# A change to a kernel

A Trainium2 kernel in raw Bass. Each change is traced through the code before it is run; then its result is given, and at the end why.

## The inputs

From the reference program:

~~~python
kernel_name = 'mk_flamingo_gated_d2_seqx_r4_7fe27d'
~~~

The reference program's inputs, by name, type and shape:

~~~text
x: float32 [32, 100, 256]
ctx_1024: float32 [32, 361, 256]
g_xattn: float32 [2]
g_ffn: float32 [2]
L0_xattn_Q_weight: float32 [256, 256]
L0_xattn_K_weight: float32 [256, 256]
L0_xattn_V_weight: float32 [256, 256]
L0_xattn_Q_A: float32 [16, 256]
L0_xattn_Q_B: float32 [256, 16]
L0_xattn_K_A: float32 [16, 256]
L0_xattn_K_B: float32 [256, 16]
L0_xattn_V_A: float32 [16, 256]
L0_xattn_V_B: float32 [256, 16]
L0_xattn_O_weight: float32 [256, 256]
L0_ffn_gate_w: float32 [8, 256]
L0_ffn_gate_b: float32 [8]
L0_ffn_w1: float32 [8, 1024, 256]
L0_ffn_b1: float32 [8, 1024]
L0_ffn_w2: float32 [8, 256, 1024]
L0_ffn_b2: float32 [8, 256]
L1_ffn_w1: float32 [1024, 256]
L1_ffn_b1: float32 [1024]
L1_ffn_w2: float32 [256, 1024]
L1_ffn_b2: float32 [256]
L1_ffn_gamma: float32 [256]
L1_ffn_beta: float32 [256]
~~~

## The kernel

This version passes the check below. Parts that the changes do not touch are left out, as marked.

~~~python
from contextlib import ExitStack
import concourse.bass as bass
from concourse import mybir
F32 = mybir.dt.float32
BF16 = mybir.dt.bfloat16
I32 = mybir.dt.int32
U32 = mybir.dt.uint32
ALU = mybir.AluOpType
ACT = mybir.ActivationFunctionType
AX = mybir.AxisListType.X
P = 128
B, S, D = 32, 100, 256
SK = 361
R = 16
E, HID = 8, 1024
KC = D // P
HC = HID // P
# ... lines 18 to 20 left out
NT = NTOK // P
SLOTS = 32
# ... lines 23 to 27 left out
CTX = KC * SK + 3 * D
RING = 5
RING3 = 8
CTX_LOADS = [len(range(r, B, RING)) if r < RING else 0 for r in range(RING3)]
QR = 4 * P
TR = 8 * S
# ... lines 34 to 36 left out
def first_batch(t):
    return P * t // S
def last_batch(t):
    return (P * t + P - 1) // S
def last_tile(b):
    return (S * b + S - 1) // P
# ... lines 43 to 49 stand in the diff
def flamingo_kernel(nc, x, xT_in, ctx_pack, small, w_qk, w_vo, low, gate, w1m, b1m, w2m, b2m, w1l, b1l, w2l, b2l, gamma, beta, out):
    rows_dram = nc.dram_tensor("token_rows", [NTOK, ROW], F32, kind="Internal").ap()
    rows_by_tile = rows_dram.rearrange("(t p) c -> p t c", p=P)
    y_dram = nc.dram_tensor("slot_outputs", [SLOTS * P, D], F32, kind="Internal").ap()
    stat_dram = nc.dram_tensor("token_scales", [NT, P], F32, kind="Internal").ap()
    stat_by_batch = stat_dram.rearrange("t p -> (t p)").rearrange("(b s) -> b s", s=S)
    out_rows = out.rearrange("b s d -> (b s) d")
    with ExitStack() as stack:
        def sb(name, shape, dt=F32):
            return stack.enter_context(nc.sbuf_tensor(name, shape, dt))
        def sem(name):
            return stack.enter_context(nc.semaphore(name))
        def sems(name, n):
            return [sem(f"{name}{i}") for i in range(n)]
        X = sb("X", [P, NT, ROW])
        W1A = sb("W1A", [P, E * KC * HID])
        W2A = sb("W2A", [P, E * HC * D])
        W1 = W1A[:, :].rearrange("p (e k h) -> p e k h", e=E, k=KC)
        W2 = W2A[:, :].rearrange("p (e c d) -> p e c d", e=E, c=HC)
        WK = sb("WK", [P, 4608])
        def view(base, at, *shape, dt=F32):
            n = 1
            for d in shape:
                n *= d
            words = n if dt == F32 else n // 2
            v = base[:, at:at + words]
            if dt != F32:
                v = v.bitcast(dt)
            if len(shape) == 2:
                v = v.rearrange("p (a b) -> p a b", a=shape[0])
            if len(shape) == 3:
                v = v.rearrange("p (a b c) -> p a b c", a=shape[0], b=shape[1])
            return v
# ... lines 83 to 87 left out
        gT = sb("gT", [P, KC, E])
        og = sb("og", [P, KC, E])
        qsum = sb("qsum", [P, KC])
# ... lines 91 to 97 stand in the diff
        iota_row = sb("iota_row", [P, P])
        iota_b = sb("iota_b", [P, P], BF16)
        part_no = sb("part_no", [P, 1])
        tile_no = sb("tile_no", [P, NT, SLOTS], BF16)
# ... lines 102 to 104 left out
        tg = sb("tg", [P, 4])
# ... lines 106 to 116 left out
        rs1 = sb("rs1", [P, NT])
# ... lines 118 to 138 left out
        expert_of = sb("expert_of", [1, SLOTS], I32)
        last_of = sb("last_of", [1, SLOTS], I32)
        id_b = sb("id_b", [P, SLOTS])
        tok_u = sb("tok_u", [P, SLOTS], U32)
        idx_c = sb("idx_c", [P, 2], U32)
        mv3, mv4 = sb("mv3", [P, NT, 2]), sb("mv4", [P, NT, 2])
        ve3, ve4 = sb("ve3", [P, NT]), sb("ve4", [P, NT])
        rs3, rs4 = sb("rs3", [P, NT]), sb("rs4", [P, NT])
        nb3 = sb("nb3", [P, NT])
# ... lines 148 to 155 stand in the diff
        tT = view(WK, 2616, KC, TR + S)
        raw_q, raw_k, raw_v, raw_o, wo_nat, eff_q, eff_k, eff_v = [
            view(W1A, 4 * EW + i * KC * D, KC, D) for i in range(8)]
        raw_qk = W1A[:, 4 * EW:4 * EW + 2 * KC * D]
        raw_vo = W1A[:, 4 * EW + 2 * KC * D:4 * EW + 5 * KC * D]
        low_sb = W1A[0:R, 3 * EW:3 * EW + 6 * D].rearrange("p (i h d) -> p i h d", i=3, h=2)
        raw_w1 = view(W1A, 6 * EW, KC * HID)
        raw_w2 = view(W1A, 7 * EW, HC * D)
        M, NG8 = view(MN, 0, KC, D), view(MN, KC * D, KC, D + E)
        place = view(WK, 0, NT, P, dt=BF16)
        carry = view(WK, 1600, NT, 2 * SLOTS, dt=BF16)
        cum, cex, acc = [view(WK, 2400 + i * E * NT, E * NT) for i in range(3)]
        le = view(WK, 2400 + 3 * E * NT, SLOTS, E)
        xs = view(WK, 0, 2, ROW)
        xsw = view(WK, 520, D)
        xsT = view(WK, 776, KC, P)
        w1s = [view(WK, 1032, HID), view(MN, 0, HID)]
# ... lines 173 to 178 stand in the diff
            n = 1
            for d in shape:
                n *= d
            v = view(W2A, at[0], *shape, dt=dt)
            at[0] += (n if dt == F32 else n // 2) + 7 & ~7
            return v
        yg = work3(2, D)
        xn3 = work3(D)
        xn3T = work3(KC, QR + P)
        s1T = [work3(3, S), work3(3, S)]
        oT = work3(KC, TR + S)
        h0 = work3(2, D)
        xq = work3(D)
        xqT = work3(KC, P, dt=BF16)
        hb = work3(HID)
        hg = work3(2, HID)
# ... lines 195 to 205 stand in the diff
            return PS[:, i, 0:n]
        def halves(i, w):
            return PS[:, i, 0:KC * w].rearrange("p (k n) -> p k n", k=KC)
        consts_set, ones_set = sem("consts_set"), sem("ones_set")
        pool_seq = sem("pool_seq")
        qk_in, vo_in, low_in, b2_in = sem("qk_in"), sem("vo_in"), sem("low_in"), sem("b2_in")
        small_in = sem("small_in")
        lraw_in = sem("lraw_in")
        x_in, xT_arr = sems("x_in", 3), sems("xT_arr", 3)
        ctx_in = sems("ctx_in", RING3)
        b1_in, expert_in, expert_ready = sem("b1_in"), sems("expert_in", E // 2), sem("expert_ready")
        low_done, qsum_done, qmean_ready, effq_done, effk_done, effv_done = sem("low_done"), sem("qsum_done"), sem("qmean_ready"), sem("effq_done"), sem("effk_done"), sem("effv_done")
        prod_done, mn_ready = sem("prod_done"), sem("mn_ready")
        gate_seq, gate_t, gT_ready, og_done, og_ready = sem("gate_seq"), sem("gate_t"), sem("gT_ready"), sem("og_done"), sem("og_ready")
        tanh_done = sem("tanh_done")
        wsum_ready, wsum_done, wround_done = sem("wsum_ready"), sem("wsum_done"), sem("wround_done")
        dve_w, quant_done, b2_scaled = sem("dve_w"), sem("quant_done"), sem("b2_scaled")
        stat1_seq, mv1_ready, ve1_done, rstd1_ready = sem("stat1_seq"), sem("mv1_ready"), sem("ve1_done"), sem("rstd1_ready")
        flip_done, rowst_ready, rowst_stored, rowsb_in, back_done, rsb_ready = sem("flip_done"), sem("rowst_ready"), sem("rowst_stored"), sem("rowsb_in"), sem("back_done"), sem("rsb_ready")
        q_done, q_ready, s_done = sem("q_done"), sem("q_ready"), sem("s_done")
        max_seq, bias_ready, exp_done, rinv_done, norm_done = sem("max_seq"), sem("bias_ready"), sem("exp_done"), sem("rinv_done"), sem("norm_done")
        t2_done, pT_ready, tt_done, tT_ready, o_done, res_done = sem("t2_done"), sem("pT_ready"), sem("tt_done"), sem("tT_ready"), sem("o_done"), sem("res_done")
        stat2_seq, mv2_ready, ve2_done, rstd2_ready, logit_done = sem("stat2_seq"), sem("mv2_ready"), sem("ve2_done"), sem("rstd2_ready"), sem("logit_done")
        rexp_done, route_seq, route_done, rows_stored = sem("rexp_done"), sem("route_seq"), sem("route_done"), sem("rows_stored")
        count_done, plan_seq, slots_ready, place_ready, inv_done, tok_ready = sem("count_done"), sem("plan_seq"), sem("slots_ready"), sem("place_ready"), sem("inv_done"), sem("tok_ready")
        idx_set, xs_in = sem("idx_set"), sems("xs_in", 2)
        xsw_ready, x_done, xsT_ready = sem("xsw_ready"), sem("x_done"), sem("xsT_ready")
        w1_ready = sem("w1_ready")
        h0_done, h1_done, hT0_ready, hT1_ready, b1_ready = sem("h0_done"), sem("h1_done"), sem("hT0_ready"), sem("hT1_ready"), sem("b1_ready")
        y_done, y_ready, y_stored = sem("y_done"), sem("y_ready"), sems("y_stored", 2)
        bc_in, gb2_seq = sem("bc_in"), sem("gb2_seq")
        yg_in = sems("yg_in", 2)
        x2_ready, stat3_seq, mv3_ready, ve3_done, rstd3_ready, nb3_ready = sem("x2_ready"), sem("stat3_seq"), sem("mv3_ready"), sem("ve3_done"), sem("rstd3_ready"), sem("nb3_ready")
        xn3_ready, t31_done, xn3T_ready = sem("xn3_ready"), sem("t31_done"), sem("xn3T_ready")
        s1_done, s1T_ready, oT_done, oT_ready, tB_done = sem("s1_done"), sem("s1T_ready"), sem("oT_done"), sem("oT_ready"), sem("tB_done")
        x3_ready, stat4_seq, mv4_ready, ve4_done, rstd4_ready = sem("x3_ready"), sem("stat4_seq"), sem("mv4_ready"), sem("ve4_done"), sem("rstd4_ready")
        h0a_done, h0b_done, amx_done, q1_done, q2_done = sem("h0a_done"), sem("h0b_done"), sem("amx_done"), sem("q1_done"), sem("q2_done")
        amh_done, h1s_done, h2s_done = sem("amh_done"), sem("h1s_done"), sem("h2s_done")
        xb_ready, inv1_ready, inv2_ready = sem("xb_ready"), sem("inv1_ready"), sem("inv2_ready")
        xq_ready, tq_done, xqT_ready, f1_done, hb_ready, gelu_done = sem("xq_ready"), sem("tq_done"), sem("xqT_ready"), sem("f1_done"), sem("hb_ready"), sem("gelu_done")
        hq_ready, th_done, hqT_ready, f2_done, out_ready = sem("hq_ready"), sem("th_done"), sem("hqT_ready"), sem("f2_done"), sem("out_ready")
        out_stored = sems("out_stored", 2)
        carrier = {mybir.EngineType.DVE: sem("dve_carrier"), mybir.EngineType.PE: sem("pe_carrier"),
                   mybir.EngineType.Pool: sem("pool_carrier"), mybir.EngineType.Activation: sem("act_carrier")}
        def ge(eng, s, v):
            if not (isinstance(v, int) and v <= 0):
                eng.wait_ge(s, v)
# ... lines 253 to 256 left out
        def behind(g, j, lag, unroll, total):
            q, r = divmod(j - lag, unroll)
            g = g + q
            if isinstance(g, int) and not 0 <= g < total // unroll:
                return None
            return unroll * g + r, g, r
        def steps(eng, step, unroll, total, ends=1):
            for g in range(ends):
                for j in range(unroll):
                    step(g, j)
            with eng.Fori(ends, total // unroll) as g:
                for j in range(unroll):
                    step(g, j)
            for g in range(total // unroll, total // unroll + ends):
                for j in range(unroll):
                    step(g, j)
# ... lines 273 to 280 left out
        def _(sp):
            def load_x(n):
                t0, t1 = STATS[n][0:2]
                sp.dma_start(X[:, t0:t1, :], x[:, t0:t1, :]).then_inc(x_in[n], 16)
            def load_xT(n):
                t0, t1 = STATS[n][0:2]
                sp.dma_start(xT[:, t0:t1, :, :], xT_in[:, t0:t1, :, :]).then_inc(xT_arr[n], 16)
            def load_ctx(b):
                sp.dma_start(ring1[b % RING], ctx_pack[b]).then_inc(ctx_in[b % RING], 16)
            def load_w1(e):
                sp.dma_start(W1A[:, e * EW:(e + 1) * EW], w1m[:, e * EW:(e + 1) * EW]).then_inc(expert_in[e // 2], 16)
            def load_w2(e):
                sp.dma_start(W2A[:, e * EW:(e + 1) * EW], w2m[:, e * EW:(e + 1) * EW]).then_inc(expert_in[e // 2], 16)
            def store_rows(g):
                ge(sp, route_done, g + 1)
                sp.dma_start(rows_by_tile[:, U * g:U * g + U, :], X[:, U * g:U * g + U, :]).then_inc(rows_stored, 16)
            sp.dma_start(raw_qk, w_qk).then_inc(qk_in, 16)
            load_x(0)
            load_xT(0)
            load_ctx(0)
            load_x(1)
# ... lines 302 to 368 stand in the diff
                    if (b - RING3 + 1) * S // P + 1 == step:
                        load_ctx3(b)
                if (t := tile_at(step, 7)) is not None:
                    ge(sp, out_ready, t + 1)
                    sp.dma_start(out_rows[P * t:P * t + P, :], osb[:, t % 2, :]).then_inc(out_stored[t % 2], 16)
            for s, n in zip(out_stored, ((NT + 1) // 2, NT // 2)):
                sp.wait_ge(s, 16 * n)
            for s in y_stored:
                sp.wait_ge(s, 16 * SLOTS // 2)
            sp.wait_ge(rows_stored, 16 * NG)
        @block.gpsimd
# ... lines 380 to 391 stand in the diff
            gp.memset(ones_f[:, :], 1.0).then_inc(consts_set, 1)
            gp.memset(nmagic[:, :], -MAGIC).then_inc(consts_set, 1)
            gp.memset(pmagic[:, :], MAGIC).then_inc(consts_set, 1)
            gp.memset(zeros[:, :], 0.0).then_inc(consts_set, 1)
            gp.iota(iota_row[:, :], [[1, P]], base=0, channel_multiplier=0,
                    allow_small_or_imprecise_dtypes=True).then_inc(consts_set, 1)
            gp.iota(iota_b[:, :], [[1, P]], base=0, channel_multiplier=0,
# ... lines 399 to 401 left out
            gp.iota(rev[:, :], [[-1, E]], base=E, channel_multiplier=0,
                    allow_small_or_imprecise_dtypes=True).then_inc(consts_set, 1)
            pool.wait_ge(consts_set, 12)
            def rstd1(n):
                t0, t1 = STATS[n][0:2]
                pool.wait_ge(mv1_ready, t1)
                gp.tensor_tensor(ve1[:, t0:t1], mv1[:, t0:t1, 1], eps_t[:, 0:1].broadcast_to([P, t1 - t0]), ALU.add).then_inc(ve1_done, 1)
                pool.wait_ge(ve1_done, n + 1)
# ... lines 410 to 423 stand in the diff
                    pool.wait_ge(mv2_ready, t + 1)
                    gp.tensor_tensor(ve2[:, t:t + 1], X[:, t, D + 1:D + 2], eps_t[:, :], ALU.add).then_inc(ve2_done, 1)
# ... lines 426 to 434 stand in the diff
            def gather_rows(g, j):
                if it := behind(g, j, 0, 2, SLOTS):
                    s, _, r = it
                    ge(pool, xsw_ready, s - 1)
                    gp.tensor_copy(idx_c[:, r:r + 1], tok_u[:, bass.ds(s, 1)]).then_inc(idx_set, 1)
                    ge_alone(pool, idx_set, s + 1)
                    gp.indirect_dma_start(xs[:, r, :], None, rows_dram,
                                          bass.IndirectOffsetOnAxis(idx_c[:, r:r + 1], 0)).then_inc(xs_in[r], 16)
            steps(pool, gather_rows, 2, SLOTS)
            for s in y_stored:
                pool.wait_ge(s, 16 * SLOTS // 2)
            for step in range(STEPS3):
                if (t := tile_at(step, 8)) is not None:
                    pool.wait_ge(q1_done, t + 1)
                    gp.tensor_scalar(inv1[:, t:t + 1], amx[:, t, 1:2], wdq[:, 0:1], 1.0, ALU.mult, ALU.mult).then_inc(inv1_ready, 1)
                if (t := tile_at(step, 2)) is not None:
                    pool.wait_ge(yg_in[t % 2], 16 * (t // 2 + 1))
                    gp.tensor_tensor(X[:, t, 0:D], X[:, t, 0:D], yg[:, t % 2, :], ALU.add).then_inc(x2_ready, 1)
                if (t := tile_at(step, 7)) is not None:
                    pool.wait_ge(mv4_ready, t + 1)
                    gp.tensor_scalar(ve4[:, t:t + 1], mv4[:, t, 1:2], 1.0 + EPS, EPS * EPS, ALU.mult, ALU.add).then_inc(ve4_done, 1)
                    pool.wait_ge(ve4_done, t + 1)
                    gp.tensor_tensor(rs4[:, t:t + 1], ve4[:, t:t + 1], nhalf[:, :], ALU.pow).then_inc(rstd4_ready, 1)
                if (t := tile_at(step, 3)) is not None:
                    pool.wait_ge(rstd3_ready, t + 1)
                    gp.tensor_scalar(nb3[:, t:t + 1], rs3[:, t:t + 1], mv3[:, t, 0:1], -1.0, ALU.mult, ALU.mult).then_inc(nb3_ready, 1)
                if (t := tile_at(step, 10)) is not None:
                    if t == 0:
                        pool.wait_ge(gb2_seq, 1)
                    pool.wait_ge(h0a_done, t + 1)
                    gp.tensor_tensor(X[:, t, 0:D], X[:, t, 0:D], gb2_bc, ALU.add).then_inc(xb_ready, 1)
                if (t := tile_at(step, 9)) is not None:
                    pool.wait_ge(h1s_done, t + 1)
                    gp.tensor_scalar(inv2[:, t:t + 1], amh[:, t, 1:2], wdq[:, 1:2], 1.0, ALU.mult, ALU.mult).then_inc(inv2_ready, 1)
                if (t := tile_at(step, 0)) is not None:
                    ge(pool, x2_ready, t - 1)
                    gp.indirect_dma_start(yg[:, t % 2, :], None, y_dram,
                                          bass.IndirectOffsetOnAxis(pos_u[:, t:t + 1], 0)).then_inc(yg_in[t % 2], 16)
                if (t := tile_at(step, 2)) is not None:
                    pool.wait_ge(mv3_ready, t + 1)
                    gp.tensor_tensor(ve3[:, t:t + 1], mv3[:, t, 1:2], eps_t[:, :], ALU.add).then_inc(ve3_done, 1)
                    pool.wait_ge(ve3_done, t + 1)
                    gp.tensor_tensor(rs3[:, t:t + 1], ve3[:, t:t + 1], nhalf[:, :], ALU.pow).then_inc(rstd3_ready, 1)
        @block.tensor
        def _(pe):
            mm = nc.tensor.matmul
# ... lines 481 to 485 left out
            for i, bk in enumerate((0, 1, 7)):
                for f in range(KC):
                    last = mm(PS[:, bk, f * D:(f + 1) * D], low_sb[:, i, 1, f * P:(f + 1) * P], low_sb[:, i, 0, :],
                              start=(f == 0), stop=(f == KC - 1), skip_group_check=True)
                last.then_inc(low_done, 1)
            pe.wait_ge(effk_done, 1)
            pe.wait_ge(effq_done, KC)
            for c in range(KC):
                for f in range(KC):
                    last = mm(bank(4 + c, D), eff_q[:, f, c * P:(c + 1) * P], eff_k[:, f, :], start=(f == 0), stop=(f == KC - 1))
            last.then_inc(prod_done, 1)
            pe.wait_ge(consts_set, 12)
# ... lines 498 to 517 stand in the diff
                pe.wait_ge(xT_arr[[n for n in range(3) if t < STATS[n][1]][0]], 16)
                ge(pe, q_ready, t)
                for c in range(KC):
                    for k in range(KC):
                        last = mm(PS[:, 0, c * P:(c + 1) * P], M[:, k, c * P:(c + 1) * P], xT[:, t, k, :], start=(k == 0), stop=(k == KC - 1))
                last.then_inc(q_done, 1)
            def scores(b):
                pe.wait_ge(q_ready, last_tile(b) + 1)
                pe.wait_ge(ctx_in[b % RING], 16 * (b // RING + 1))
                ge(pe, exp_done, b - 1)
                at0 = S * b % QR
# ... lines 529 to 539 left out
            def weigh_rows(b):
# ... lines 541 to 544 left out
                for c in range(KC):
                    for k, (k0, kn) in enumerate(KEYS):
                        at0 = KC * SK + k * D + c * P
                        last = mm(PS[:, 4, c * S:(c + 1) * S], ring1[b % RING][0:kn, at0:at0 + P], pT[0:kn, b % 2, k, :], start=(k == 0), stop=(k == 2))
                last.then_inc(tt_done, 1)
            def project(t):
# ... lines 551 to 555 left out
                bk, at0 = OB[t % 2], P * t % TR
                for k in range(KC):
                    mm(PS[:, bk, 0:D + E], tT[:, k, at0:at0 + P], NG8[:, k, :], start=(k == 0), stop=(k == KC - 1), skip_group_check=True)
                for k in range(KC):
# ... lines 560 to 565 stand in the diff
                for k in range(KC):
# ... lines 567 to 578 stand in the diff
                    for c in range(KC):
                        for f in range(KC):
                            mm(PS[:, 4 + c, 0:D], eff_v[:, f, c * P:(c + 1) * P], raw_o[:, f, :], start=(f == 0), stop=(f == KC - 1))
                        for f in range(KC):
                            last = mm(PS[:, 4 + c, D:D + E], eff_v[:, f, c * P:(c + 1) * P], og[:, f, :], start=(f == 0), stop=(f == KC - 1))
                    last.then_inc(prod_done, 1)
                if 0 <= i - 1 < B:
                    flip_probs(i - 1)
                if (t := STARTS_AT.get(i + 1)) is not None:
                    q_tile(t)
                if (t := ENDS_AT.get(i - 2)) is not None:
# ... lines 590 to 597 stand in the diff
                    mm(PS[:, 1, 0:2 * QC], ones_f[:, :], wstat[:, :], start=True, stop=True).then_inc(wsum_done, 1)
            pe.wait_ge(route_done, NG)
# ... lines 600 to 602 left out
            mm(PS[:, 1, 0:E * NT], ones_b[:, :], oh, start=True, stop=True).then_inc(count_done, 1)
            mm(PS[:, 0, 0:E * NT], tri[:, :], oh, start=True, stop=True).then_inc(count_done, 1)
# ... lines 605 to 617 left out
            def step2(g, j):
                if it := behind(g, j, 1, 2, SLOTS):
                    s, _, r = it
# ... lines 621 to 636 left out
                if it := behind(g, j, 0, 2, SLOTS):
                    s, _, r = it
                    ge(pe, xsw_ready, s + 1)
                    transposes(5, xsw, P, KC).then_inc(x_done, 1)
                if it := behind(g, j, 1, 2, SLOTS):
                    s, _, r = it
# ... lines 643 to 658 left out
            def scores3(b):
                pe.wait_ge(xn3T_ready, last_tile(b) + 1)
                pe.wait_ge(ctx_in[b % RING3], 16 * (CTX_LOADS[b % RING3] + b // RING3 + 1))
                ge(pe, s1T_ready, b)
                at0 = S * b % QR
# ... lines 664 to 668 left out
            def weigh_rows3(b):
                pe.wait_ge(s1T_ready, b + 1)
                ge(pe, oT_ready, b)
                for c in range(KC):
                    for k, (k0, kn) in enumerate(KEYS):
                        at0 = KC * SK + k * D + c * P
# ... lines 675 to 681 left out
            for step in range(STEPS3):
# ... lines 683 to 688 left out
                if (t := tile_at(step, 4)) is not None:
                    pe.wait_ge(xqT_ready, t + 1)
                    ge(pe, hb_ready, t)
                    for half in range(2):
                        for k in range(KC):
                            last = mm(PS[:, 4 + half, :], xqT[:, k, :], w1q[:, k, half * 512:(half + 1) * 512],
# ... lines 695 to 698 left out
                if (t := tile_at(step, 2)) is not None:
                    pe.wait_ge(oT_ready, last_batch(t) + 1)
                    ge(pe, x3_ready, t)
# ... lines 702 to 714 stand in the diff
                if (t := tile_at(step, 3)) is not None:
                    pe.wait_ge(xq_ready, t + 1)
# ... lines 717 to 727 left out
        def _(act):
# ... lines 729 to 735 left out
            act.dma_start(small_bc[:, :], small.partition_broadcast(P)).then_inc(small_in, 16)
# ... lines 737 to 740 left out
            nc.scalar.activation(tg[:, :], small_bc[:, 0:4], ACT.Tanh).then_inc(tanh_done, 1)
            act.wait_ge(prod_done, 1)
# ... lines 743 to 746 left out
            def qT_copy(t):
# ... lines 748 to 750 left out
                at0 = P * t % QR
                if at0 == 0 and t > 0:
                    copy(qT[:, :, QR:QR + P], halves(0, P))
                copy(qT[:, :, at0:at0 + P], halves(0, P)).then_inc(q_ready, 1)
# ... lines 755 to 764 left out
            def tT_copy(b):
                act.wait_ge(tt_done, b + 1)
                if b >= 8:
                    act.wait_ge(o_done, last_tile(b - 8) + 1)
                at0 = S * b % TR
                if at0 == 0 and b > 0:
                    copy(tT[:, :, TR:TR + S], halves(4, S))
                copy(tT[:, :, at0:at0 + S], halves(4, S)).then_inc(tT_ready, 1)
# ... lines 773 to 775 left out
            for i in range(STEPS1):
# ... lines 777 to 782 left out
                if i == 0:
                    act.wait_ge(prod_done, 2)
                    for c in range(KC):
                        nc.scalar.activation(NG8[:, c, :], bank(4 + c, D + E), ACT.Identity, scale=tg[:, 0:1]).then_inc(mn_ready, 1)
                if i in ROUTE_STEP:
                    act.wait_ge(route_seq, LINKS * ROUTE_STEP.index(i) + 2)
# ... lines 789 to 802 left out
                if 0 <= i - 1 < B:
                    tT_copy(i - 1)
            for g in (NG - 2, NG - 1):
# ... lines 806 to 811 stand in the diff
                    ge(act, h0_done, s + 1)
                    for c in range(HC // 2):
                        last = nc.scalar.activation(hT[:, c, :], PS[:, 0, c * P:(c + 1) * P], ACT.Relu, bias=b1s[:, r, c:c + 1])
                    last.then_inc(hT0_ready, 1)
                if it := behind(g, j, 0, 2, SLOTS):
                    ge(act, x_done, it[0] + 1)
                    copy(flat(xsT[:, :, :]), bank(5, D)).then_inc(xsT_ready, 1)
            steps(act, step2, 2, SLOTS)
            def s1T_copy(b):
# ... lines 821 to 823 left out
                copy(s1T[b % 2][0:TAIL, 2, :], PS[0:TAIL, 1, 2 * S:3 * S], scale=1.0 / S).then_inc(s1T_ready, 1)
            def oT_copy(b):
                act.wait_ge(oT_done, b + 1)
                if b >= 8:
                    act.wait_ge(tB_done, last_tile(b - 8) + 1)
                at0 = S * b % TR
                if at0 == 0 and b > 0:
                    copy(oT[:, :, TR:TR + S], halves(2, S))
                copy(oT[:, :, at0:at0 + S], halves(2, S)).then_inc(oT_ready, 1)
# ... lines 833 to 837 left out
            for step in range(STEPS3):
                if (t := tile_at(step, 1)) is not None:
# ... lines 840 to 842 left out
                    at0 = P * t % QR
                    if at0 == 0 and t > 0:
                        copy(xn3T[:, :, QR:QR + P], halves(0, P))
                    copy(xn3T[:, :, at0:at0 + P], halves(0, P)).then_inc(xn3T_ready, 1)
# ... lines 847 to 880 left out
        def _(dve):
# ... lines 882 to 888 left out
            dve.wait_ge(low_done, 1)
# ... lines 890 to 893 left out
            v.tensor_scalar(qmean[:, :], qsum[:, :], -1.0 / D, None, ALU.mult).then_inc(qmean_ready, 1)
            dve.wait_ge(low_done, 2)
            v.tensor_tensor(flat(eff_k[:, :, :]), PS[:, 1, :], flat(raw_k[:, :, :]), ALU.add).then_inc(effk_done, 1)
            def stats1(n, tiles):
                dve.wait_ge(x_in[n], 16)
                for t in tiles:
                    v.bn_stats(st[:, t % 2, :], X[:, t, 0:D]).then_inc(stat1_seq, 1)
                    dve.wait_ge(stat1_seq, t + 1)
# ... lines 902 to 909 stand in the diff
                dve.wait_ge(back_done, n + 1)
                v.tensor_copy(rsb[0:S, b0:b1], PS[0:S, 1, 0:b1 - b0]).then_inc(rsb_ready, 1)
            stats1(0, range(*STATS[0][0:2]))
            dve.wait_ge(small_in, 16 * 2)
            v.tensor_reduce(gsum[:, 0:1], gate_sb[:, :], AX, ALU.add).then_inc(gate_seq, 1)
            dve.wait_ge(gate_seq, 1)
# ... lines 916 to 922 stand in the diff
            def bc(ap, n_):
                return ap.unsqueeze(2).broadcast_to([ap.shape[0], ap.shape[1], n_])
            def route(g, piece):
# ... lines 926 to 984 left out
                else:
                    v.tensor_tensor(X[:, mine, D + 1], w_tab[:, mine], rs2[:, mine], ALU.mult).then_inc(route_done, 1)
# ... lines 987 to 995 left out
            def weight_means():
# ... lines 997 to 999 left out
                v.tensor_scalar(wmean[:, :], wmean[:, :], 1.0 / (HID * D), EPS, ALU.mult, ALU.max).then_inc(dve_w, 1)
# ... lines 1001 to 1003 left out
                v.tensor_tensor(wdq[:, 1:2], wmean[:, 1:2], tg[:, 3:4], ALU.mult).then_inc(dve_w, 1)
# ... lines 1005 to 1009 left out
            def weight_clamp(w):
                dve.wait_ge(dve_w, 4 + QC * (w + 1))
# ... lines 1012 to 1039 stand in the diff
                    weight_ints(i - QUANT_ROUND - 1)
                if i in (QUANT_ROUND + 9, QUANT_ROUND + 10):
                    weight_clamp(i - QUANT_ROUND - 9)
                if i == QUANT_ROUND + 12:
                    dve.wait_ge(b2_in, 16)
                    v.tensor_scalar(flat(b2_bc[:, :, :]), flat(b2_bc[:, :, :]), tg[:, 2:3], None, ALU.mult).then_inc(b2_scaled, 1)
                route_slot(i, 1)
                if i < B:
                    dve.wait_ge(exp_done, i + 1)
# ... lines 1049 to 1054 stand in the diff
                    v.tensor_tensor(X[:, t, 0:D], PS[:, OB[t % 2], 0:D], X[:, t, 0:D], ALU.add).then_inc(res_done, 1)
                route_slot(i, 3)
                if (t := ENDS_AT.get(i - 2)) is not None:
# ... lines 1058 to 1113 left out
            v.scalar_tensor_tensor(tok_u[:, :], id_b[:, :], float(P), PS[:, 2, 0:SLOTS], ALU.mult, ALU.add).then_inc(tok_ready, 1)
# ... lines 1115 to 1117 left out
            def step2(g, j):
                now, before = behind(g, j, 0, 2, SLOTS), behind(g, j, 1, 2, SLOTS)
                if now:
# ... lines 1121 to 1123 left out
                    v.tensor_scalar(xsw, xs[:, r, 0:D], xs[:, r, D:D + 1], xs[:, r, D + 1:ROW], ALU.subtract, ALU.mult).then_inc(xsw_ready, 1)
# ... lines 1125 to 1131 left out
                if before:
                    s, _, r = before
# ... lines 1134 to 1142 left out
                if before:
                    s, sg, r = before
                    e = dve.value_load(expert_of[0:1, bass.ds(s, 1)], min_val=0, max_val=E - 1)
                    ge(dve, y_stored[r], 16 * sg)
# ... lines 1147 to 1154 stand in the diff
                    v.reciprocal(amh[:, t, 2:3], amh[:, t, 1:2]).then_inc(h2s_done, 1)
                if (t := tile_at(step, 5)) is not None:
                    dve.wait_ge(rstd4_ready, t + 1)
                    dve.wait_ge(h0a_done, t + 1)
                    v.scalar_tensor_tensor(h0[:, t % 2, :], h0[:, t % 2, :], rs4[:, t:t + 1], beta_bc,
                                           ALU.mult, ALU.add).then_inc(h0b_done, 1)
# ... lines 1161 to 1165 left out
                if (t := tile_at(step, 8)) is not None:
# ... lines 1167 to 1170 left out
                    v.scalar_tensor_tensor(osb[:, t % 2, :], PS[:, 3, 0:D], inv2[:, t:t + 1], X[:, t, 0:D],
                                           ALU.mult, ALU.add).then_inc(out_ready, 1)
                if (t := tile_at(step, 5)) is not None:
                    dve.wait_ge(h0b_done, t + 1)
                    v.tensor_reduce(amx[:, t, 0:1], h0[:, t % 2, :], AX, ALU.max, apply_absolute_value=True).then_inc(amx_done, 1)
# ... lines 1176 to 1181 stand in the diff
                if (t := tile_at(step, 5)) is not None:
                    dve.wait_ge(amx_done, t + 1)
                    v.tensor_scalar(amx[:, t, 1:2], amx[:, t, 0:1], EPS, 1.0 / 127, ALU.max, ALU.mult).then_inc(q1_done, 1)
                if (t := tile_at(step, 4)) is not None:
                    dve.wait_ge(tB_done, t + 1)
                    v.scalar_tensor_tensor(X[:, t, 0:D], PS[:, 3, 0:D], tg[:, 1:2], X[:, t, 0:D], ALU.mult, ALU.add).then_inc(x3_ready, 1)
# ... lines 1188 to 1198 left out
                if (t := tile_at(step, 6)) is not None:
                    dve.wait_ge(amh_done, t + 1)
                    v.tensor_scalar(amh[:, t, 1:2], amh[:, t, 0:1], EPS, 1.0 / 127, ALU.max, ALU.mult).then_inc(h1s_done, 1)
                if (t := tile_at(step, 4)) is not None:
                    dve.wait_ge(mv4_ready, t + 1)
                    ge(dve, xq_ready, t - 1)
                    v.scalar_tensor_tensor(h0[:, t % 2, :], X[:, t, 0:D], mv4[:, t, 0:1], gamma_bc,
                                           ALU.subtract, ALU.mult).then_inc(h0a_done, 1)
# ... lines 1207 to 1250 left out
~~~

## The check

Each version is built for the chip and then run in the instruction-level simulator with its race detector on. The run must end, and the outputs must be finite and agree with the reference within bounds. A version can fail by a data race, a semaphore race, a deadlock, NaN or inf, wrong values, a read of memory that it has not written, or a refusal by the build. The simulator fills memory that was never written with NaN and refuses most reads of bytes that still belong to an earlier tile. The race detector takes semaphore waits and drains, with what follows from them, as order. Queue order serves between TensorE's matmuls and transposes, except in the row-tile case below; on another engine it does not order a compute instruction's write after an earlier compute instruction's read, whatever the distance. It also counts as data races, when nothing orders them, two engines on one PSUM bank and 32-partition quadrant, reads included; two matmuls from different row tiles of one tiling mode into one bank and quadrant; and two Pool instructions in which different Q7 cores both read or both write the same 16 partitions, the cores being counted from each operand's start partition. A wait on an engine's compute instruction covers its earlier compute instructions. Most reads of SBUF or PSUM bytes last written under another tensor's name are refused, padding included.

## Change 1, to the kernel above

~~~diff
--- before.py
+++ after.py
@@ -43,7 +43,8 @@
 STARTS_AT = {first_batch(t): t for t in range(NT)}
 ENDS_AT = {last_batch(t): t for t in range(NT)}
 STATS = [(0, 4, 0, 5), (4, 12, 5, 15), (12, NT, 15, B)]
-STAT_STEP = [None, 3, 12]
+FLIP_STEP = [None, 1, 9]
+BACK_STEP = [None, 4, 13]
 ROUTE_STEP = [last_batch(U * g + U - 1) + 3 for g in range(NG)]
 STEPS1 = B + 3
 QUANT_ABS, QUANT_MEAN, QUANT_ROUND = 7, 15, 17
@@ -91,7 +92,8 @@
         qmean = sb("qmean", [P, KC])
         b1_tab = sb("b1_tab", [P, E, HC])
         b2_bc = sb("b2_bc", [P, E, D])
-        ident = sb("ident", [P, P])
+        band = sb("band", [P, 3 * P])
+        ident = band[:, P:2 * P]
         tri = sb("tri", [P, P], BF16)
         ones_b = sb("ones_b", [P, P], BF16)
         ones_f = sb("ones_f", [P, P])
@@ -148,8 +150,9 @@
         amh, amx = sb("amh", [P, NT, 3]), sb("amx", [P, NT, 3])
         inv1, inv2 = sb("inv1", [P, NT]), sb("inv2", [P, NT])
         EW = KC * HID
-        ring1 = [W2A[:, EW + r * CTX:EW + (r + 1) * CTX] for r in range(RING)]
-        xT = view(W2A, EW + RING * CTX, NT, KC, P)
+        ring1 = [W2A[:, 2 * EW + r * CTX:2 * EW + (r + 1) * CTX] for r in range(3)]
+        ring1 += [W1A[:, e * EW:e * EW + CTX] for e in (2, 3)]
+        xT = view(W2A, 2 * EW + 3 * CTX, NT, KC, P)
         qT = view(WK, 0, KC, QR + P)
         probs = view(WK, 1280, 2, SK)
         pT = view(WK, 2016, 2, 3, S)
@@ -173,6 +176,7 @@
         hT = view(WK, 2056, HC, P)
         ysb = view(WK, 3080, 2, D)
         b1s = view(WK, 3592, 2, HC)
+        gamma_bc, beta_bc, gb2_bc = [view(WK, 3616 + i * D, D) for i in range(3)]
         ring3 = [W1A[:, r * CTX:(r + 1) * CTX] for r in range(RING3)]
         at = [0]
         def work3(*shape, dt=F32):
@@ -195,11 +199,7 @@
         hq = work3(HID)
         hqT = work3(HC, P, dt=BF16)
         osb = work3(2, D)
-        gamma_bc = work3(D)
-        beta_bc = work3(D)
         b1_bc = work3(HID)
-        b2raw_bc = work3(D)
-        gb2_bc = work3(D)
         PS = stack.enter_context(nc.psum_tensor("PS", [P, 8, 512], F32))
         SB, OB = (2, 6), (5, 7)
         def bank(i, n):
@@ -302,67 +302,59 @@
             sp.dma_start(raw_vo, w_vo).then_inc(vo_in, 16)
             load_ctx(1)
             load_ctx(2)
+            load_x(2)
+            load_ctx(3)
+            sp.wait_ge(low_done, 3)
+            load_ctx(4)
             load_xT(1)
-            load_ctx(3)
-            load_ctx(4)
-            load_x(2)
             for b in range(RING, B):
                 ge(sp, tt_done, b - RING + 1)
                 load_ctx(b)
-                if b == 5:
+                if b == 6:
                     load_xT(2)
-                if b == 6:
+                if b == 7:
                     sp.dma_start(raw_w1, w1l).then_inc(lraw_in, 16)
-                if b == 7:
+                if b == 8:
                     sp.dma_start(raw_w2, w2l).then_inc(lraw_in, 16)
-                if b == 9:
+                if b == 11:
                     load_w1(0)
-                if b == 11:
+                if b == 14:
+                    load_w2(0)
+                if b == 17:
                     load_w1(1)
-                if b == 13:
-                    load_w1(2)
-                if b == 15:
-                    sp.wait_ge(prod_done, 2)
-                    load_w1(3)
                 if b == 18:
                     store_rows(0)
+                if b == 20:
+                    load_w2(1)
                 if b == 22:
                     sp.dma_start(b1_tab[:, :, :], b1m).then_inc(b1_in, 16)
                     sp.dma_start(b2_bc[:, :, :], b2m.partition_broadcast(P)).then_inc(b2_in, 16)
                 if b == 24:
                     store_rows(1)
-                if b == 25:
-                    load_w2(0)
                 if b == 31:
                     store_rows(2)
-            sp.wait_ge(tt_done, B)
-            load_w2(1)
-            load_w2(2)
-            sp.wait_ge(o_done, NT)
-            load_w2(3)
             sp.wait_ge(quant_done, 2)
-            for e in range(4, E):
+            for s in xs_in:
+                sp.wait_ge(s, 16)
+            for e in range(2, E):
                 load_w1(e)
                 load_w2(e)
+            for v, src in ((gamma_bc, gamma), (beta_bc, beta), (gb2_bc, b2l)):
+                sp.dma_start(v, src.partition_broadcast(P)).then_inc(bc_in, 16)
             for e in range(0, E, 2):
                 sp.wait_ge(expert_in[e // 2], 64)
                 sp.sem_inc(expert_ready, 2)
-            def store_y(g, j):
-                if it := behind(g, j, 1, 2, SLOTS):
-                    s, _, r = it
-                    ge(sp, y_ready, s + 1)
-                    sp.dma_start(y_dram[bass.ds(s * P, P), :], ysb[:, r, :]).then_inc(y_stored[r], 16)
-            steps(sp, store_y, 2, SLOTS)
             def load_ctx3(b):
                 ge(sp, oT_done, b - RING3 + 1)
                 sp.dma_start(ring3[b % RING3], ctx_pack[b]).then_inc(ctx_in[b % RING3], 16)
             sp.wait_ge(h1_done, SLOTS)
-            for b in range(4):
-                load_ctx3(b)
+            load_ctx3(0)
+            load_ctx3(1)
+            for s in yg_in:
+                sp.wait_ge(s, 16)
             sp.wait_ge(y_done, SLOTS)
-            for v, src in ((gamma_bc, gamma), (beta_bc, beta), (b1_bc, b1l), (b2raw_bc, b2l)):
-                sp.dma_start(v, src.partition_broadcast(P)).then_inc(bc_in, 16)
-            for b in range(4, RING3):
+            sp.dma_start(b1_bc, b1l.partition_broadcast(P)).then_inc(bc_in, 16)
+            for b in range(2, RING3):
                 load_ctx3(b)
             for step in range(STEPS3):
                 for b in range(RING3, B):
@@ -380,12 +372,12 @@
         def _(pool):
             gp = nc.gpsimd
             gp.memset(ones_b[:, :], 1.0).then_inc(ones_set, 1)
-            gp.memset(ident[:, :], 0.0).then_inc(pool_seq, 1)
+            gp.memset(band[:, :], 0.0).then_inc(pool_seq, 1)
             gp.memset(tri[:, :], 1.0).then_inc(pool_seq, 1)
             gp.memset(nhalf[:, :], -0.5).then_inc(consts_set, 1)
             gp.memset(eps_t[:, :], EPS).then_inc(consts_set, 1)
             pool.wait_ge(pool_seq, 2)
-            gp.affine_select(out=ident[:, :], in_=ident[:, :], compare_op=ALU.not_equal, fill=1.0, base=0,
+            gp.affine_select(out=ident, in_=ident, compare_op=ALU.not_equal, fill=1.0, base=0,
                              pattern=[[-1, P]], channel_multiplier=1).then_inc(consts_set, 1)
             gp.affine_select(out=tri[:, :], in_=tri[:, :], compare_op=ALU.is_gt, fill=0.0, base=0,
                              pattern=[[1, P]], channel_multiplier=-1).then_inc(consts_set, 1)
@@ -410,14 +402,13 @@
                 gp.tensor_tensor(rs1[:, t0:t1], ve1[:, t0:t1], nhalf[:, 0:1].broadcast_to([P, t1 - t0]), ALU.pow).then_inc(rstd1_ready, 1)
             def regroup(n):
                 t0, t1, b0, b1 = STATS[n]
-                pool.wait_ge(rowst_ready, n + 1)
+                pool.wait_ge(rowst_ready, n)
                 pool.dma_start(stat_dram[t0:t1, :], rows_t[0:t1 - t0, :]).then_inc(rowst_stored, 16)
-                pool.wait_ge(rowst_stored, 16 * (n + 1))
+                pool.wait_ge(rowst_stored, 16 * n)
                 pool.dma_start(rows_b[0:b1 - b0, :], stat_by_batch[b0:b1, :]).then_inc(rowsb_in, 16)
             rstd1(0)
             gp.iota(tile_no[:, :, :], [[1, NT], [0, SLOTS]], base=0, channel_multiplier=0,
                     allow_small_or_imprecise_dtypes=True).then_inc(consts_set, 1)
-            regroup(0)
             for i in range(STEPS1):
                 t = ENDS_AT.get(i - 2)
                 if t is not None:
@@ -426,9 +417,8 @@
                     pool.wait_ge(ve2_done, t + 1)
                     gp.tensor_tensor(rs2[:, t:t + 1], ve2[:, t:t + 1], nhalf[:, :], ALU.pow).then_inc(rstd2_ready, 1)
                 for n in (1, 2):
-                    if i == STAT_STEP[n] - 1:
+                    if i == FLIP_STEP[n]:
                         rstd1(n)
-                    if i == STAT_STEP[n]:
                         regroup(n)
             pool.wait_ge(tok_ready, 1)
             pool.wait_ge(rows_stored, 16 * NG)
@@ -498,20 +488,26 @@
             def scales_to_rows(n):
                 t0, t1 = STATS[n][0:2]
                 pe.wait_ge(rstd1_ready, n + 1)
-                ge(pe, rsb_ready, n)
-                if n == 0:
-                    pe.wait_ge(effk_done, 1)
-                nc.tensor.transpose(PS[0:t1 - t0, 1, 0:P], rs1[:, t0:t1], ident[:, :]).then_inc(flip_done, 1)
+                pe.wait_ge(rsb_ready, n)
+                nc.tensor.transpose(PS[0:t1 - t0, 1, 0:P], rs1[:, t0:t1], ident).then_inc(flip_done, 1)
             def rows_to_batches(n):
                 b0, b1 = STATS[n][2:4]
-                pe.wait_ge(rowsb_in, 16 * (n + 1))
-                pe.wait_ge(rowst_ready, n + 1)
+                pe.wait_ge(rowsb_in, 16 * n)
+                pe.wait_ge(rowst_ready, n)
                 nc.tensor.transpose(PS[0:S, 1, 0:b1 - b0], rows_b[0:b1 - b0, :], ident[0:b1 - b0, 0:b1 - b0]).then_inc(back_done, 1)
             pe.wait_ge(gate_seq, 3)
             for k in range(KC):
                 last = nc.tensor.transpose(PS[:, 3, k * E:(k + 1) * E], gate_sb[:, k * P:(k + 1) * P], ident[0:E, 0:E])
             last.then_inc(gate_t, 1)
-            scales_to_rows(0)
+            def scales_by_band():
+                t0, t1, b0, b1 = STATS[0]
+                pe.wait_ge(rstd1_ready, 1)
+                for b in range(b0, b1):
+                    tiles = range(S * b // P, last_tile(b) + 1)
+                    for t in tiles:
+                        off = P + S * b - P * t
+                        last = mm(PS[0:S, 1, b:b + 1], band[:, off:off + S], rs1[:, t:t + 1], start=(t == tiles[0]), stop=(t == tiles[-1]))
+                last.then_inc(back_done, 1)
             def q_tile(t):
                 if t == 0:
                     pe.wait_ge(mn_ready, KC)
@@ -560,6 +556,7 @@
                     last = mm(PS[:, bk, D:D + E], xT[:, t, k, :], gT[:, k, :], start=False, stop=(k == KC - 1), skip_group_check=True)
                 last.then_inc(o_done, 1)
             q_tile(0)
+            scales_by_band()
             pe.wait_ge(gT_ready, 1)
             pe.wait_ge(vo_in, 16)
             for c in range(KC):
@@ -567,12 +564,9 @@
                     last = mm(PS[:, 3, 64 + c * E:64 + (c + 1) * E], wo_nat[:, k, c * P:(c + 1) * P], gT[:, k, :], start=(k == 0), stop=(k == KC - 1))
             last.then_inc(og_done, 1)
             for i in range(STEPS1):
-                if i in STAT_STEP:
-                    scales_to_rows(STAT_STEP.index(i))
                 if i < B:
                     scores(i)
                 if i == 0:
-                    rows_to_batches(0)
                     pe.wait_ge(effv_done, 1)
                     pe.wait_ge(og_ready, 1)
                     pe.wait_ge(mn_ready, KC)
@@ -590,8 +584,10 @@
                     project(t)
                 if 0 <= i - 1 < B:
                     weigh_rows(i - 1)
-                if i - 1 in STAT_STEP:
-                    rows_to_batches(STAT_STEP.index(i - 1))
+                if i in FLIP_STEP:
+                    scales_to_rows(FLIP_STEP.index(i))
+                if i in BACK_STEP:
+                    rows_to_batches(BACK_STEP.index(i))
                 if i == QUANT_MEAN:
                     pe.wait_ge(wsum_ready, 2 * QC)
                     pe.wait_ge(rsb_ready, 3)
@@ -702,13 +698,13 @@
                     ge(pe, out_ready, t - 3)
                     at0 = P * t % TR
                     for c in range(KC):
-                        last = nc.tensor.transpose(PS[:, 3, c * P:(c + 1) * P], oT[:, c, at0:at0 + P], ident[:, :])
+                        last = nc.tensor.transpose(PS[:, 3, c * P:(c + 1) * P], oT[:, c, at0:at0 + P], ident)
                     last.then_inc(tB_done, 1)
                 if (t := tile_at(step, 5)) is not None:
                     pe.wait_ge(hq_ready, t + 1)
                     ge(pe, hqT_ready, t)
                     for c in range(HC):
-                        last = nc.tensor.transpose(PS[:, 6 + c // 4, c % 4 * P:(c % 4 + 1) * P], hq[:, c * P:(c + 1) * P], ident[:, :])
+                        last = nc.tensor.transpose(PS[:, 6 + c // 4, c % 4 * P:(c % 4 + 1) * P], hq[:, c * P:(c + 1) * P], ident)
                     last.then_inc(th_done, 1)
                 batches(step, 2)
                 batches(step, 3)
@@ -806,6 +802,10 @@
                 act.wait_ge(route_done, g + 1)
                 act.dma_start(rows_by_tile[:, U * g:U * g + U, :], X[:, U * g:U * g + U, :]).then_inc(rows_stored, 16)
             def step2(g, j):
+                if it := behind(g, j, 2, 2, SLOTS):
+                    s, _, r = it
+                    ge(act, y_ready, s + 1)
+                    act.dma_start(y_dram[bass.ds(s * P, P), :], ysb[:, r, :]).then_inc(y_stored[r], 16)
                 if it := behind(g, j, 1, 2, SLOTS):
                     s, _, r = it
                     ge(act, b1_ready, s + 1)
@@ -902,8 +902,8 @@
                     v.bn_aggr(mv1[:, t, :], st[:, t % 2, :]).then_inc(mv1_ready, 1)
             def scales_out(n):
                 t0, t1 = STATS[n][0:2]
-                dve.wait_ge(flip_done, n + 1)
-                ge(dve, rowst_stored, 16 * n)
+                dve.wait_ge(flip_done, n)
+                ge(dve, rowst_stored, 16 * (n - 1))
                 v.tensor_copy(rows_t[0:t1 - t0, :], PS[0:t1 - t0, 1, 0:P]).then_inc(rowst_ready, 1)
             def scales_back(n):
                 b0, b1 = STATS[n][2:4]
@@ -916,7 +916,6 @@
             v.tensor_scalar(gsum[:, 1:2], gsum[:, 0:1], 1.0 / D, None, ALU.mult).then_inc(gate_seq, 1)
             dve.wait_ge(gate_seq, 2)
             v.tensor_scalar(gate_sb[:, :], gate_sb[:, :], gsum[:, 1:2], None, ALU.subtract).then_inc(gate_seq, 1)
-            scales_out(0)
             dve.wait_ge(vo_in, 16)
             dve.wait_ge(low_done, 3)
             v.tensor_tensor(flat(eff_v[:, :, :]), PS[:, 7, :], flat(raw_v[:, :, :]), ALU.add).then_inc(effv_done, 1)
@@ -1012,28 +1011,23 @@
                 v.tensor_scalar(pair[w][1], pair[w][1], -1.0, None, ALU.max).then_inc(quant_done, 1)
             dve.wait_ge(consts_set, 13)
             dve.wait_ge(tanh_done, 1)
+            scales_back(0)
+            stats1(1, range(4, 8))
             for i in range(STEPS1):
-                if i == 0:
-                    scales_back(0)
-                for n in (1, 2):
-                    if i == STAT_STEP[n] + 2:
-                        scales_back(n)
+                if i - 1 in BACK_STEP:
+                    scales_back(BACK_STEP.index(i - 1))
                 if i < B:
                     dve.wait_ge(s_done, i + 1)
                     v.tensor_reduce(negmax[0:S, i:i + 1], PS[0:S, SB[i % 2], 0:SK], AX, ALU.max, negate=True).then_inc(max_seq, 1)
                     dve.wait_ge(max_seq, i + 1)
                     v.tensor_tensor(ebias[0:S, i:i + 1], negmax[0:S, i:i + 1], rsb[0:S, i:i + 1], ALU.mult).then_inc(bias_ready, 1)
-                if i in STAT_STEP:
-                    scales_out(STAT_STEP.index(i))
                 if (t := ENDS_AT.get(i - 3)) is not None:
                     dve.wait_ge(rstd2_ready, t + 1)
                     v.scalar_tensor_tensor(logit[:, t % U, :], PS[:, OB[t % 2], D:D + E], rs2[:, t:t + 1], small_bc[:, 4:4 + E],
                                            ALU.mult, ALU.add).then_inc(logit_done, 1)
                 route_slot(i, 0)
-                if i < 3:
-                    stats1(1, range(4 + 3 * i, min(7 + 3 * i, 12)))
-                if 4 <= i < 11:
-                    stats1(2, range(12 + 2 * (i - 4), min(14 + 2 * (i - 4), NT)))
+                if 2 <= i < 9:
+                    stats1(2, range(12 + 2 * (i - 2), min(14 + 2 * (i - 2), NT)))
                 if i == QUANT_MEAN:
                     weight_means()
                 if 0 <= i - QUANT_ROUND - 1 < 2 * QC:
@@ -1049,6 +1043,10 @@
                     v.reciprocal(rinv[0:S, i:i + 1], rowsum[0:S, i:i + 1]).then_inc(rinv_done, 1)
                     dve.wait_ge(rinv_done, i + 1)
                     v.tensor_scalar(probs[0:S, i % 2, :], probs[0:S, i % 2, :], rinv[0:S, i:i + 1], None, ALU.mult).then_inc(norm_done, 1)
+                if i == 0:
+                    stats1(1, range(8, 12))
+                if i - 1 in FLIP_STEP:
+                    scales_out(FLIP_STEP.index(i - 1))
                 route_slot(i, 2)
                 if (t := ENDS_AT.get(i - 2)) is not None:
                     dve.wait_ge(o_done, t + 1)
@@ -1147,8 +1145,8 @@
                     ge(dve, y_done, s + 1)
                     v.scalar_tensor_tensor(ysb[:, r, :], PS[:, 4, 0:D], tg[:, 2:3], b2_bc[:, e, :], ALU.mult, ALU.add).then_inc(y_ready, 1)
             steps(dve, step2, 2, SLOTS, ends=2)
-            dve.wait_ge(bc_in, 16 * 4)
-            v.tensor_scalar(gb2_bc, b2raw_bc, tg[:, 3:4], None, ALU.mult).then_inc(gb2_seq, 1)
+            dve.wait_ge(bc_in, 16 * 3)
+            v.tensor_scalar(gb2_bc, gb2_bc, tg[:, 3:4], None, ALU.mult).then_inc(gb2_seq, 1)
             for step in range(STEPS3):
                 if (t := tile_at(step, 7)) is not None:
                     dve.wait_ge(h1s_done, t + 1)
@@ -1176,6 +1174,8 @@
                 if (t := tile_at(step, 6)) is not None:
                     dve.wait_ge(f1_done, t + 1)
                     dve.wait_ge(inv1_ready, t + 1)
+                    if t == 0:
+                        dve.wait_ge(bc_in, 16 * 4)
                     ge(dve, gelu_done, t)
                     v.scalar_tensor_tensor(hb[:, :], flat(PS[:, 4:6, :]), inv1[:, t:t + 1],
                                            b1_bc, ALU.mult, ALU.add).then_inc(hb_ready, 1)
~~~

### Trace

1. The diff hunk by hunk.
- Constants: `STAT_STEP` becomes `FLIP_STEP` [None,1,9] and `BACK_STEP` [None,4,13].
- `band` [P,3P] replaces `ident`, which is now its middle third.
- `ring1` moves to W2A from 2·EW (3 slots) plus W1A experts 2 and 3. `xT` moves with it.
- `gamma_bc`, `beta_bc`, `gb2_bc` move into WK at 3616. `b2raw_bc` goes.
- SP: new load order, waits on `low_done`, `xs_in`, `yg_in`; y stores leave SP; `bc_in` gets 3 early DMAs and 1 late one.
- Pool: `band` memset; regroup(0) removed; counts shift by one.
- PE: `scales_by_band` in bank 1; flips and backs at new steps.
- ACT: y store at lag 2.
- DVE: counts, `stats1` split, `bc_in` waits of 48 and 64.

2. Band layout. EW=2048 and CTX=2·361+768=1490. Ring slots 0..2 take W2A 4096..8566, and `xT` takes 25·2·128=6400 words to 14966, below 16384. Slot 3 is W1A 4096..5586 and slot 4 is 6144..7634. `low_sb` occupies 6144..7680 of 16 partitions. Does ctx 4 overwrite live low-rank factors? `sp.wait_ge(low_done, 3)` stands before `load_ctx(4)`, and the printed reads of `low_sb` are the PE matmuls that increment it. Closed.

3. `load_w2(0)` at b=14 writes W2A 0..2048 and `load_w2(1)` at b=20 writes 2048..4096. Both lie below the new ring. No printed stage-one view uses them.

4. Do experts 2..7 overwrite ring slots or `xT` while PE reads? SP now waits `quant_done` 2 and `xs_in` 16 on both. Pool issues those gathers after `tok_ready`, which follows the plan, `route_done` NG and thus all projections and weighings. Gathers 0 and 1 need `xsw_ready` -1 and 0, so neither needs an expert load. Neither overwrite nor cycle arises. The second gather on `xs_in[0]` needs `xsw_ready` 1, so the 16 can only come from the first.

5. WK 3616..4384 overlaps `tT` (2616..4416). The same `xs_in` wait puts the three broadcasts after the last `tT` read. In stage two `b1s` ends at 3592+16=3608. The new views are clear of it.

6. The band matmul: `band[p,c]` is 1 where c=P+p. For b=1, tiles are 0 and 1: t=0 gives off=228 and picks p=100+s for s<28; t=1 gives off=100 and picks p=s-28 for the rest. For b=4, S·b=400 and the tile is 3 alone with off=144. The largest end is at most 255+100, below 384. Each column's group starts and ends before the next start, so clearing bank bits does no harm. Bank 1 held eff_k's product, and PE waited `effk_done` earlier. `rs1` tiles 0..3 exist after `rstd1_ready` 1, and the memset plus select precede `consts_set` 12. Correct.

7. Flip and back counts. back_done is 1 from the band, then 2 and 3, matching `n + 1`. flip_done is 1 and 2, matching `n`. n=1: DVE has tiles 4..11 after i=0; Pool at i=1 does rstd1(1); PE flips at the end of i=1; DVE copies at i=2; Pool's two DMAs follow; PE goes back at i=4; DVE `scales_back(1)` opens i=5, just before batch 5 needs it. n=2: tiles 12..24 finish at i=8, the flip is at 9, the copy at 10, the back at 13, and `rsb` 15.. is written at 14. Pool at i=9 issues rstd2 of tile 5 before blocking in regroup(2); DVE's i=10 logit needs only that. No cycle. `rows_t` reuse waits `rowst_stored` 16, and flip(2) waits `rsb_ready` 2, which covers `rows_b`.

8. y store on ACT: lag 2 gives (g-1, j), so g=0 is skipped, g=1 stores 0 and 1, and g=16 stores 30 and 31. All 32 go out with `ends=1`. ACT iteration i waits `y_ready` i-1, for slot i-2; DVE produces that in its iteration i-1, needing ACT's hT copies of iteration i-1 only. DVE's wait 16·sg before reusing `ysb[r]` needs slot s-2's store from ACT iteration s, while DVE is at iteration s+1. No deadlock is visible; the middle PE lines are left out.

9. `bc_in`. SP issues gamma, beta and b2l, each `.then_inc(bc_in, 16)`, total 48. It later issues `sp.dma_start(b1_bc, ...).then_inc(bc_in, 16)`. DVE runs `dve.wait_ge(bc_in, 16 * 3)` after its last step2, then reads and rewrites `gb2_bc`. Can the fourth DMA's increments help meet 48? That needs the fourth to be in flight while one of the first three is not complete and the DVE wait is not passed.

10. SP's waits between: `expert_in` (other DMAs), `h1_done`, `yg_in` 16 on both, `y_done`. The `yg_in` gathers come from Pool after all `y_stored`. Those need DVE's last `y_ready`, which precedes the `bc_in` wait in DVE order. Pool's gathers for t=0 and 1 need `x2_ready` -1 and 0, not `gb2_seq`; Pool asks for that only at step 10. So no wait of SP follows either the completion of the three loads or DVE's wait. Issue order on SP does not help: the Trainium skill's DMA page says completion is not FIFO per issuing engine, and that two DMAs in flight on one semaphore let an earlier count be met by the later one's engines.

11. Consequence: 48 can be reached as parts of four DMAs, with b1's increments in place of one of b2l's. The previous version waited for the full 64 only, so it had no such partial count. The later wait of 64 at t==0 is sound in itself. In time the three loads are likely long finished, so values would probably be right; the order is nevertheless missing on every schedule.

12. Remaining: `b1_bc` lands in W2A after `y_done` SLOTS, so the w2 reads are over, and the first hb waits 64. The in-place gb2 scaling is elementwise and Pool waits `gb2_seq`. The `yg_in` second increments follow `x2_ready`, so SP's wait of 16 is unambiguous. SBUF grows by 1 KiB for `band`, and the total cannot be formed.

13. Forecast: the ring, band, flip and store moves all close on printed waits. The partial wait for 48 on `bc_in`, with a fourth unordered DMA on that semaphore, stays open and should be reported as a semaphore race. The residual doubt is whether the detector counts a late increment whose predecessors are practically finished.

Verdict before the run: it fails with a semaphore race (chance of passing: 22 in 100).

### Result

The version produced NaN or inf.

~~~text
NonfiniteError: token_scales has 12 nan elements, 1.2%
~~~

## Trying a fix

The message counts 12 NaN in `token_scales`, 1.2%. That fits the 1000 scales read by `stat_by_batch[b0:b1, :]` for n=1: batches 5 to 14 are tokens 500 to 1499. Its store fills `stat_dram[4:12, :]`, tokens 512 to 1535. Tokens 500 to 511, twelve of them, belong to tile 3, which `regroup(0)` used to store. The change removed that call, and `scales_by_band` never writes DRAM. For n=2, tokens 1500 to 1535 lie in tile 11, stored by n=1. A repair can store tile 3 as well; widening flip, copy and store for n=1 to tiles 3 to 11 keeps the band path. Separately, steps 9 to 11 hold: `b1_bc` can add to `bc_in` before the three loads finish. SP can wait for 48 first.

~~~diff
--- before.py
+++ after.py
@@ -354,4 +354,5 @@
                 sp.wait_ge(s, 16)
             sp.wait_ge(y_done, SLOTS)
+            sp.wait_ge(bc_in, 16 * 3)
             sp.dma_start(b1_bc, b1l.partition_broadcast(P)).then_inc(bc_in, 16)
             for b in range(2, RING3):
@@ -403,4 +404,5 @@
             def regroup(n):
                 t0, t1, b0, b1 = STATS[n]
+                t0 -= int(n == 1)
                 pool.wait_ge(rowst_ready, n)
                 pool.dma_start(stat_dram[t0:t1, :], rows_t[0:t1 - t0, :]).then_inc(rowst_stored, 16)
@@ -488,4 +490,5 @@
             def scales_to_rows(n):
                 t0, t1 = STATS[n][0:2]
+                t0 -= int(n == 1)
                 pe.wait_ge(rstd1_ready, n + 1)
                 pe.wait_ge(rsb_ready, n)
@@ -903,4 +906,5 @@
             def scales_out(n):
                 t0, t1 = STATS[n][0:2]
+                t0 -= int(n == 1)
                 dve.wait_ge(flip_done, n)
                 ge(dve, rowst_stored, 16 * (n - 1))
~~~

Nine tiles are flipped, copied and stored for n=1, so every token of batches 5 to 14 is written; `rs1` of tile 3 is ready before `rstd1_ready` 2. The left-out shape of `rows_t` likely holds the 13 rows of n=2, so nine fit. The new SP wait depends only on three DMAs already issued, which closes the partial count without a cycle. A fault in the moved buffers or left-out lines may still show. Chance of passing: 80 in 100.

The patched version passed the check.

The pass confirms that storing tile 3 with group 1 removes the NaN; the patched version was not run on a chip. The patch cures the fault, keeps the band path and gives up nothing of the change. That `rows_t` has room for nine tiles was a guess at a left-out line. The new wait for 48 on `bc_in` closes steps 9 to 11, at the price of holding `b1_bc` and the context loads from 2 on behind three loads. No run tested it alone, so the pass does not prove that the check needed it.

## Why change 1 failed

The deciding rule is in the check's text: memory never written holds NaN, so a load may read only elements that an earlier store has filled. Before the change `regroup(0)` stored tiles 0 to 3 ahead of group 1, and `STATS` could split by tiles and by batches at different tokens.

A chip would be harmed too: by the code, batch 5 would scale its first twelve tokens with whatever that DRAM held.

The trace in hindsight. Step 7 stopped short. It followed `regroup` through its counts, "back_done is 1 from the band, then 2 and 3", and the later steps never compared the DRAM range written with the range read. It was assumed that removing `regroup(0)` removed only the path for batches 0 to 4. The line `STATS = [(0, 4, 0, 5), (4, 12, 5, 15), (12, NT, 15, B)]` shows otherwise: 4·128 = 512 is above 5·100 = 500.

The race in steps 9 to 11 is a separate matter. The hazard of two DMAs in flight on one semaphore is in the Trainium skill, and no printed wait of the failing version excludes it. That run ended on the NaN, and the patched version already has the new wait, so no run shows whether the detector reports the race. Step 13 predicted a semaphore race where the result was NaN, and its claim that the moves of ring, band, flip and store "all close on printed waits" was false for the flip, since no store of tile 3 was left.

To carry over. When a change removes one of several stores to a DRAM scratch, compare the element range each remaining load reads with the ranges still stored, especially where the two sides group by different sizes, here tiles of 128 and batches of 100.
